# Layer-norm statistics split into finer steps and re-placed within the vector engine's attention loop

A Trainium2 kernel in raw Bass, reviewed for correctness before it was run.

## The reference

~~~python
import numpy as np
import jax
import jax.numpy as jnp
def _softmax(x, axis=-1):
    return jax.nn.softmax(x, axis=axis)
def _gelu(x):
    return jax.nn.gelu(x, approximate=True)
def _silu(x):
    return jax.nn.silu(x)
def _sigmoid(x):
    return jax.nn.sigmoid(x)
def _layernorm(x, axis=-1, eps=1e-05):
    m = jnp.mean(x, axis=axis, keepdims=True)
    v = jnp.var(x, axis=axis, keepdims=True)
    return (x - m) / jnp.sqrt(v + eps)
def _scatter_add(tgt, idx, src, axis=0):
    return tgt.at[idx].add(src)
def _segment_sum(src, seg, n):
    return jax.ops.segment_sum(src, seg, n)
kernel_name = 'mk_macaron_d1_jaxref_r8_7b8864'
def setup_inputs(seed: int=0):
    np.random.seed(seed)
    _w = jnp.asarray
    def _L0_attn_setup():
        import jax, jax.numpy as jnp
        import numpy as np
        B, S, E, H, G = (2, 256, 256, 16, 4)
        D = E // H
        key = jax.random.key(seed)
        ks = jax.random.split(key, 7)
        scale = 1.0 / np.sqrt(E)
        x = jax.random.normal(ks[0], (B, S, E), dtype=jnp.float32)
        Wq = jax.random.normal(ks[1], (H, E, D), dtype=jnp.float32) * scale
        bq = jax.random.normal(ks[2], (H, D), dtype=jnp.float32) * 0.02
        Wk = jax.random.normal(ks[3], (G, E, D), dtype=jnp.float32) * scale
        bk = jax.random.normal(ks[4], (G, D), dtype=jnp.float32) * 0.02
        Wv = jax.random.normal(ks[5], (G, E, D), dtype=jnp.float32) * scale
        bv = jax.random.normal(ks[6], (G, D), dtype=jnp.float32) * 0.02
        return {'x': x, 'Wq': Wq, 'bq': bq, 'Wk': Wk, 'bk': bk, 'Wv': Wv, 'bv': bv}
    _L0_attn_in = _L0_attn_setup()
    def _L0_ffn_setup():
        import jax, jax.numpy as jnp
        import numpy as np
        H, I, E = (256, 512, 8)
        B, S = (2, 256)
        key = jax.random.key(seed)
        ks = jax.random.split(key, 5)
        scale = 0.02
        return {'hidden_states': jax.random.normal(ks[0], (B, S, H), dtype=jnp.float32), 'router_w': jax.random.normal(ks[1], (H, E), dtype=jnp.float32) * scale, 'gate_w': jax.random.normal(ks[2], (E, H, I), dtype=jnp.float32) * scale, 'up_w': jax.random.normal(ks[3], (E, H, I), dtype=jnp.float32) * scale, 'down_w': jax.random.normal(ks[4], (E, I, H), dtype=jnp.float32) * scale}
    _L0_ffn_in = _L0_ffn_setup()
    _d = {'L0_attn_x': _L0_attn_in['x'], 'L0_attn_Wq': _L0_attn_in['Wq'], 'L0_attn_bq': _L0_attn_in['bq'], 'L0_attn_Wk': _L0_attn_in['Wk'], 'L0_attn_bk': _L0_attn_in['bk'], 'L0_attn_Wv': _L0_attn_in['Wv'], 'L0_attn_bv': _L0_attn_in['bv'], 'L0_ffn_router_w': _L0_ffn_in['router_w'], 'L0_ffn_gate_w': _L0_ffn_in['gate_w'], 'L0_ffn_up_w': _L0_ffn_in['up_w'], 'L0_ffn_down_w': _L0_ffn_in['down_w']}
    _x0 = _d['L0_attn_x']
    _d['L0_attn_x'] = jax.random.normal(jax.random.fold_in(jax.random.key(seed), 1), (8, 256, 256), dtype=_x0.dtype)
    del _x0
    return _d
def reference(L0_attn_x, L0_attn_Wq, L0_attn_bq, L0_attn_Wk, L0_attn_bk, L0_attn_Wv, L0_attn_bv, L0_ffn_router_w, L0_ffn_gate_w, L0_ffn_up_w, L0_ffn_down_w):
    def _L0_attn_ref(x, Wq, bq, Wk, bk, Wv, bv):
        import jax, jax.numpy as jnp
        import numpy as np
        B, S, E, H, G = (2, 256, 256, 16, 4)
        D = E // H
        h, e, d = Wq.shape
        g = Wk.shape[0]
        per = h // g
        s = x.shape[1]
        q = jnp.einsum('bse,hed->bhsd', x, Wq) + bq[None, :, None, :]
        kg = jnp.einsum('bse,ged->bgsd', x, Wk) + bk[None, :, None, :]
        vg = jnp.einsum('bse,ged->bgsd', x, Wv) + bv[None, :, None, :]
        k = jnp.repeat(kg, per, axis=1)
        v = jnp.repeat(vg, per, axis=1)
        scores = jnp.einsum('bhqd,bhkd->bhqk', q, k) * (1.0 / np.sqrt(d))
        causal = jnp.triu(jnp.ones((s, s), dtype=bool), k=1)
        scores = jnp.where(causal[None, None, :, :], -jnp.inf, scores)
        attn = jax.nn.softmax(scores, axis=-1)
        out = jnp.einsum('bhqk,bhkd->bhqd', attn, v)
        return out.transpose(0, 2, 1, 3).reshape(x.shape[0], s, h * d)
    def _L0_ffn_ref(hidden_states, router_w, gate_w, up_w, down_w):
        import jax, jax.numpy as jnp
        import numpy as np
        H, I, E = (256, 512, 8)
        B, S = (2, 256)
        hidden_shape = hidden_states.shape
        x = hidden_states.reshape(-1, hidden_shape[-1])
        route = jax.nn.sigmoid(x @ router_w)
        max_ind = jnp.argmax(route, axis=1)
        max_prob = jnp.take_along_axis(route, max_ind[:, None], axis=1)
        out = jnp.zeros_like(x)
        num_experts = gate_w.shape[0]
        for e in range(num_experts):
            mask = (max_ind == e)[:, None]
            h = jax.nn.silu(x @ gate_w[e]) * (x @ up_w[e])
            out = out + jnp.where(mask, h @ down_w[e], 0.0)
        out = out * max_prob
        return out.reshape(hidden_shape)
    x = L0_attn_x
    x = x + 0.5 * _L0_ffn_ref(_layernorm(x, axis=-1), L0_ffn_router_w, L0_ffn_gate_w, L0_ffn_up_w, L0_ffn_down_w)
    x = x + _L0_attn_ref(_layernorm(x, axis=-1), L0_attn_Wq, L0_attn_bq, L0_attn_Wk, L0_attn_bk, L0_attn_Wv, L0_attn_bv)
    x = x + 0.5 * _L0_ffn_ref(_layernorm(x, axis=-1), L0_ffn_router_w, L0_ffn_gate_w, L0_ffn_up_w, L0_ffn_down_w)
    return x
_drawn_inputs = setup_inputs
def setup_inputs(seed=0):
    import zlib
    import numpy as np
    out = dict(_drawn_inputs(seed))
    spreads = {}
    factors = {'L0_attn_bq': 8.0,
     'L0_attn_bk': 8.0,
     'L0_ffn_router_w': 4.376,
     'L0_ffn_gate_w': 4.08,
     'L0_ffn_up_w': 4.045,
     'L0_ffn_down_w': 4.043}
    for name, (base, spread) in spreads.items():
        noise = np.random.default_rng([zlib.crc32(name.encode()), seed]).standard_normal(out[name].shape)
        drawn = base * np.exp(spread * noise) if base else spread * noise
        out[name] = jnp.asarray(drawn.astype(out[name].dtype))
    for name, factor in factors.items():
        out[name] = (out[name] * factor).astype(out[name].dtype)
    return out
~~~

## The kernel before

This version passed the check below.

Parts that the change does not touch are left out, as marked.

~~~python
from contextlib import ExitStack, nullcontext
import concourse.bass as bass
import numpy as np
from concourse import mybir
F32 = mybir.dt.float32
BF16 = mybir.dt.bfloat16
I32 = mybir.dt.int32
ALU = mybir.AluOpType
ACT = mybir.ActivationFunctionType
AX = mybir.AxisListType
P = 128
B, S, H = 8, 256, 256
T = B * S
NT = T // P
C = H // P
TB = S // P
NE, I = 8, 512
IC = I // P
NS = NT + NE - 1
WE = 3 * C * I
NH, NG, D = 16, 4, 16
HG = NH // NG
PAD = 2 * T
EPS = 1e-5
RSQRT_MAGIC = float(0x5F3759DF)
NEG = -1e30
Q_PART = (0, 0, 0, 2, 1, 1)
K_PART = (2, 1, 0, 0, 0, 1)
KROWS = len(Q_PART) * D
LATE = 9
EARLY = NE // 2
XG, OB, QB, VB = 4, 4, 3, 4
CONST = {"ident": P, "c128": NS + 1, "desc": NE, "lower": NE * NE, "jrow": NS, "toks": NT * 2}
CONST_AT = dict(zip(CONST, np.cumsum([0] + list(CONST.values())[:-1]).tolist()))
CONST_N = sum(CONST.values())
CONSTB = {"identb": P, "before": P, "ones": P, "iota": P, "mask": HG * P}
CONSTB_AT = dict(zip(CONSTB, np.cumsum([0] + list(CONSTB.values())[:-1]).tolist()))
CONSTB_N = sum(CONSTB.values())
# ... lines 39 to 43 left out
def constants():
# ... lines 45 to 63 left out
    put(b, CONSTB_AT, "mask", np.tile(np.where(p[None, :] > p[:, None], NEG, 0.0), (1, HG)))
    return f, b
def macaron(nc, x, wq, bq, wk, bk, wv, bv, router, gate, up, down, constf, constb, zrow,
            out):
    with ExitStack() as ctx:
        def sb(name, shape, dt=F32):
            return ctx.enter_context(nc.sbuf_tensor(name, shape, dt))
        def sem(name):
            return ctx.enter_context(nc.semaphore(name))
        def dram(name, shape, dt=F32):
            return nc.dram_tensor(name, shape, dt).ap()
# ... lines 75 to 81 left out
        W = sb("W", [P, NE * WE])
        xt = sb("xt", [P, NT, H])
        xn = sb("xn", [P, 2, TB, H])
        xnT = sb("xnT", [P, 2, C, S])
# ... lines 86 to 95 left out
        cb = sb("cb", [P, CONSTB_N], BF16)
        bn = sb("bn", [P, NT, 6])
        mv = sb("mv", [P, NT, 2])
        ve = sb("ve", [P, NT])
# ... lines 100 to 121 left out
        J = sb("J", [P, NT, NS])
# ... lines 123 to 132 left out
        area = sb("area", [P, QB * (NH + NG) * S // 2])
        xn0 = area[:, 0:NT * H].rearrange("p (t f) -> p t f", t=NT)
        lgT = area[0:NE, NT * H:NT * H + T]
        def part(at, *shape):
            n = int(np.prod(shape))
            names = "abc"[:len(shape)]
            v = area[:, at:at + n]
            if len(shape) > 1:
                v = v.rearrange(f"p ({' '.join(names)}) -> p {' '.join(names)}",
                                **dict(zip(names, shape)))
            return v, at + n
        xg, used = part(0, XG, 2 * H)
        xT, used = part(used, 2, C, P)
        sil, used = part(used, 2, I)
        hh, used = part(used, 2, I)
        hT, used = part(used, 2, IC, P)
        ob, area_ffn = part(used, OB, H)
        q32 = sb("q32", [P, 2, S])
        qr = sb("qr", [P, 2, S])
        qp = sb("qp", [P, 3, 2, S], BF16)
        k32 = sb("k32", [NG * D, S])
        kr = sb("kr", [NG * D, S])
        kp = sb("kp", [NG * D, 3, S], BF16)
        half = QB * NH * S // 2
        Qs = area[:, 0:half].bitcast(BF16).rearrange("p (r h s) -> p r h s", r=QB, h=NH)
        Ks = area[:, half:].bitcast(BF16).rearrange("p (r h s) -> p r h s", r=QB, h=NG)
        V = sb("V", [P, VB, TB, NG, 2 * D])
        mxa = sb("mxa", [P, 2, TB, NH])
        nmx = sb("nmx", [P, TB, NH], BF16)
        mT = sb("mT", [NH, S], BF16)
        fin = sb("fin", [1, 2])
        PT = sb("PT", [P, 2, 3 * 512])
        OT = sb("OT", [P, 2, S])
        rc = sb("rc", [P, TB, HG])
        at = sb("at", [P, TB, HG * D])
        bank = [ctx.enter_context(nc.psum_tensor(f"bank{i}", [P, 512], F32)) for i in range(8)]
        bankm = bank[6][:, 0:P].bitcast(BF16)
        def cst(name):
            return cf[:, CONST_AT[name]:CONST_AT[name] + CONST[name]]
        def cstb(name):
            return cb[:, CONSTB_AT[name]:CONSTB_AT[name] + CONSTB[name]]
        ident, identb = cst("ident"), cstb("identb")
        rsf = rs[:].bitcast(F32)
        s_x = [sem(f"s_x{b}") for b in range(B)]
        s_cst = sem("s_cst")
        s_aw = sem("s_aw")
        s_w = [sem(f"s_w{i}") for i in range(NE // EARLY)]
        s_x2 = [sem(f"s_x2_{b}") for b in range(B)]
        s_const = sem("s_const")
        dve = sem("dve")
        pool = sem("pool")
        s_st = [sem(f"s_st{k}") for k in range(3)]
        s_rs = [sem(f"s_rs{k}") for k in range(3)]
        s_xn = [sem(f"s_xn{k}") for k in range(3)]
        s_xp = [sem(f"s_xp{k}") for k in range(3)]
        s_xs = [sem(f"s_xs{k}") for k in range(3)]
        s_row = [sem(f"s_row{l}") for l in range(2)]
        s_pace = sem("s_pace")
        s_lr = sem("s_lr")
        s_lt = sem("s_lt")
        s_lp = [sem(f"s_lp{l}") for l in range(2)]
        s_ls = [sem(f"s_ls{l}") for l in range(2)]
        s_ex = [sem(f"s_ex{l}") for l in range(2)]
        s_oh = [sem(f"s_oh{l}") for l in range(2)]
        s_rk = [sem(f"s_rk{l}") for l in range(2)]
        s_va = [sem(f"s_va{l}") for l in range(2)]
        s_jj = [sem(f"s_jj{l}") for l in range(2)]
        s_r5 = [sem(f"s_r5{l}") for l in range(2)]
        s_rj = [sem(f"s_rj{l}") for l in range(2)]
        s_sl = [sem(f"s_sl{l}") for l in range(2)]
        s_ix = [sem(f"s_ix{l}") for l in range(2)]
        f_g = [[sem(f"f_g{l}_{i}") for i in range(XG)] for l in range(2)]
        f_gx = [sem(f"f_gx{i}") for i in range(XG)]
        f_s = [[sem(f"f_s{l}_{i}") for i in range(OB)] for l in range(2)]
        f_xp = [sem(f"f_xp{l}") for l in range(2)]
        f_xs = [sem(f"f_xs{l}") for l in range(2)]
        f_gp = [sem(f"f_gp{l}") for l in range(2)]
        f_up = [sem(f"f_up{l}") for l in range(2)]
        f_si = [sem(f"f_si{l}") for l in range(2)]
        f_h = [sem(f"f_h{l}") for l in range(2)]
        f_hp = [sem(f"f_hp{l}") for l in range(2)]
        f_hs = [sem(f"f_hs{l}") for l in range(2)]
        f_y = [sem(f"f_y{l}") for l in range(2)]
        f_o = [sem(f"f_o{l}") for l in range(2)]
        a_q = sem("a_q")
        a_kv = sem("a_kv")
        a_q32 = sem("a_q32")
        a_k32 = sem("a_k32")
        a_v = sem("a_v")
        a_qh = sem("a_qh")
        a_qr = sem("a_qr")
        a_qm = sem("a_qm")
        a_ql = sem("a_ql")
        a_qd = sem("a_qd")
        a_qs = [sem(f"a_qs{i}") for i in range(QB)]
        a_a = sem("a_a")
        a_am = sem("a_am")
        a_nm = sem("a_nm")
        a_mp = sem("a_mp")
        a_md = sem("a_md")
        a_ms = sem("a_ms")
        a_mq = [sem(f"a_mq{i}") for i in range(QB)]
        a_st = sem("a_st")
        a_e = sem("a_e")
        a_pm = sem("a_pm")
        a_o = sem("a_o")
        a_os = sem("a_os")
        a_ot = sem("a_ot")
        a_x3 = sem("a_x3")
        s_fin = [sem(f"s_fin{l}") for l in range(2)]
        block = ctx.enter_context(nc.Block())
        LN_GROUPS = (((0, 1), (1, 3), (3, 5), (5, B)), ((0, 1), (1, 3), (3, 5)))
        def tiles(k, i):
            b0, b1 = LN_GROUPS[k][i]
            return TB * b0, TB * b1
        def ln_stats(k, b, seen):
            t0, t1 = tiles(k, b)
            for t in range(t0, t1):
                if t % TB == 0:
                    nc.vector.wait_ge((s_x, s_x2)[k][t // TB], 16)
                nc.vector.bn_stats(bn[:, t, :], xt[:, t, :]).then_inc(dve, 1)
            seen[0] += t1 - t0
            nc.vector.wait_ge(dve, seen[0])
            for t in range(t0, t1):
                nc.vector.bn_aggr(mv[:, t, :], bn[:, t, :]).then_inc(dve, 1)
            seen[0] += t1 - t0
            nc.vector.wait_ge(dve, seen[0])
            link(nc.vector.tensor_scalar(ve[:, t0:t1], mv[:, t0:t1, 1], EPS, None, ALU.add), seen)
            link(nc.vector.tensor_scalar(hv[:, t0:t1], ve[:, t0:t1].bitcast(I32), 1, None,
                                         ALU.arith_shift_right), seen)
            nc.vector.tensor_scalar(rs[:, t0:t1], hv[:, t0:t1], -1.0, RSQRT_MAGIC,
                                    ALU.mult, ALU.add).then_inc(s_st[k], 1)
        def link(ins, seen):
            seen[0] += 1
            ins.then_inc(dve, 1)
            nc.vector.wait_ge(dve, seen[0])
        def mark(ins, seen):
            seen[0] += 1
            ins.then_inc(dve, 1)
        def plink(ins, seen):
            seen[0] += 1
            ins.then_inc(pool, 1)
            nc.gpsimd.wait_ge(pool, seen[0])
        def newton(v, r, n, done, seen):
            for step in range(3):
                plink(nc.gpsimd.tensor_tensor(n, r, r, ALU.mult), seen)
                plink(nc.gpsimd.tensor_tensor(n, n, v, ALU.mult), seen)
                plink(nc.gpsimd.tensor_scalar(n, n, -0.5, 1.5, ALU.mult, ALU.add), seen)
                last = nc.gpsimd.tensor_tensor(r, r, n, ALU.mult)
                if step < 2:
                    plink(last, seen)
            last.then_inc(done, 1)
        def newton_dve(v, r, n, done, seen):
            for step in range(3):
                link(nc.vector.scalar_tensor_tensor(out=n, in0=r, scalar=-0.5, in1=r,
                                                    op0=ALU.mult, op1=ALU.mult), seen)
                link(nc.vector.tensor_tensor(n, n, v, ALU.mult), seen)
                last = nc.vector.scalar_tensor_tensor(out=r, in0=n, scalar=1.5, in1=r,
                                                      op0=ALU.add, op1=ALU.mult)
                if step < 2:
                    link(last, seen)
            last.then_inc(done, 1)
        def ln_newton(k, i, seen):
            t0, t1 = tiles(k, i)
            eng, steps = (nc.vector, newton_dve) if i == 0 else (nc.gpsimd, newton)
            eng.wait_ge(s_st[k], i + 1)
            steps(ve[:, t0:t1], rsf[:, t0:t1], nw[:, t0:t1], s_rs[k], seen)
        def of_round(a, b):
            a = a.rearrange("p (b t) -> p b t", t=TB)
            lo, hi = max(b - 1, 0), b + 5
            if b == 0:
                return a[:, hi:hi + 1]
            return a[:, lo:hi + 1:hi - lo] if hi < B else a[:, lo:lo + 1]
        def round_tiles(b):
            return ([TB * (b - 1) + i for i in range(TB)] if b >= 1 else []) + \
                   ([TB * (b + 5) + i for i in range(TB)] if b + 5 < B else [])
        def round_stats(b, seen):
            if b >= 1:
                nc.vector.wait_ge(a_x3, NG * b)
            if b + 5 < B:
                nc.vector.wait_ge(s_x2[b + 5], 16)
            for t in round_tiles(b):
                mark(nc.vector.bn_stats(bn[:, t, :], xt[:, t, :]), seen)
        def round_aggr(b, seen):
            nc.vector.wait_ge(dve, seen[0])
            for t in round_tiles(b):
                mark(nc.vector.bn_aggr(mv[:, t, :], bn[:, t, :]), seen)
        def round_eps(b, seen):
            nc.vector.wait_ge(dve, seen[0])
            mark(nc.vector.tensor_scalar(of_round(ve[:], b), of_round(mv[:, :, 1], b), EPS, None, ALU.add), seen)
        def round_half(b, seen):
            nc.vector.wait_ge(dve, seen[0])
            mark(nc.vector.tensor_scalar(of_round(hv[:], b), of_round(ve[:].bitcast(I32), b), 1, None,
                                         ALU.arith_shift_right), seen)
        def round_guess(b, seen):
            nc.vector.wait_ge(dve, seen[0])
            nc.vector.tensor_scalar(of_round(rs[:], b), of_round(hv[:], b), -1.0, RSQRT_MAGIC,
                                    ALU.mult, ALU.add).then_inc(s_st[2], 1)
        def round_newton(b, seen):
            eng, steps = (nc.vector, newton_dve) if b == B else (nc.gpsimd, newton)
            eng.wait_ge(s_st[2], b + 1)
            steps(of_round(ve[:], b), of_round(rsf, b), of_round(nw[:], b), s_rs[2], seen)
        def ln_apply(k, b):
            done, n = ((s_rs[0], 1 + (b >= 1) + (b >= 3) + (b >= 5)), (s_rs[1], 1 + (b >= 1) + (b >= 3)) if b < 5 else (s_rs[2], b - 4),
                       (s_rs[2], b + 2))[k]
            nc.vector.wait_ge(done, n)
            dst = (xn0[:, TB * b:TB * b + TB], xn[:, b % 2], xnr[:])[k]
            if k == 1 and b >= 2:
                nc.vector.wait_ge(s_xp[k], b - 1)
            if k == 2 and b >= 1:
                nc.vector.wait_ge(s_row[1], 32 * b)
                nc.vector.wait_ge(s_xp[k], b)
            for i in range(TB):
                t = TB * b + i
                nc.vector.tensor_scalar(dst[:, i, :], xt[:, t, :], mv[:, t, 0:1], rsf[:, t:t + 1],
                                        ALU.subtract, ALU.mult).then_inc(s_xn[k], 1)
        def ln_transpose(k, b, ps):
            src = (xn0[:, TB * b:TB * b + TB], xn[:, b % 2], xnr[:])[k]
            nc.tensor.wait_ge(s_xn[k], TB * (b + 1))
            o = ps[:].rearrange("p (c s) -> p c s", c=C)
            for i in range(TB):
                for c in range(C):
                    last = nc.tensor.transpose(o[:, c, i * P:(i + 1) * P],
                                               src[:, i, c * P:(c + 1) * P], ident)
            last.then_inc(s_xp[k], 1)
        def ln_evacuate(k, b, ps):
            nc.scalar.wait_ge(s_xp[k], b + 1)
            dst = xnT[:, b % 2] if k < 2 else xnrT[:]
            nc.scalar.copy(dst, ps[:].rearrange("p (c s) -> p c s", c=C)).then_inc(s_xs[k], 1)
        def logits(b, ps):
            src = xnrT[:]
            nc.tensor.wait_ge(s_xs[2], b + 1)
            for i in range(TB):
                for c in range(C):
                    last = nc.tensor.matmul(ps[:, i * NE:(i + 1) * NE], src[:, c, i * P:(i + 1) * P],
                                            wr[:, c, :], start=(c == 0), stop=(c == C - 1))
            last.then_inc(s_lp[1], 1)
        def logits_rows(b):
            nc.tensor.wait_ge(s_xs[0], b + 1)
            if b >= 2:
                nc.tensor.wait_ge(s_lt, b - 1)
            for c in range(C):
                last = nc.tensor.matmul(bank[4 + b % 2][0:NE, 0:S], wr[:, c, :], xnT[:, b % 2, c, :],
                                        start=(c == 0), stop=(c == C - 1))
            last.then_inc(s_lr, 1)
        def logits_rows_copy(b):
            nc.scalar.wait_ge(s_lr, b + 1)
            nc.scalar.copy(lgT[:, S * b:S * b + S], bank[4 + b % 2][0:NE, 0:S]).then_inc(s_lt, 1)
        def logits_turn():
            nc.tensor.wait_ge(s_lt, B)
            for t in range(NT):
                last = nc.tensor.transpose(bank[4][:, t * NE:(t + 1) * NE], lgT[:, t * P:(t + 1) * P],
                                           ident[0:NE, 0:NE])
            last.then_inc(s_lp[0], 1)
        def logits_copy(b, ps):
            nc.vector.wait_ge(s_lp[1], b + 1)
            nc.vector.tensor_copy(lg[:, TB * b:TB * b + TB, :],
                                  ps[:, 0:TB * NE].rearrange("p (t e) -> p t e", e=NE)).then_inc(s_ls[1], 1)
        def rows_written(eng, l):
            eng.wait_ge(s_row[l], 16 * (l + 1) * B)
        def write_rows(eng, l, b):
            k = 2 * l
            src = xn0[:, TB * b:TB * b + TB] if k == 0 else xnr[:]
            dst = (lnrows, rows)[l][S * b:S * b + S, :].rearrange("(t p) f -> p t f", p=P)
            eng.wait_ge(s_xn[k], TB * (b + 1))
            if l == 1:
                eng.dma_start(dst[:, :, 0:H], xt[:, TB * b:TB * b + TB, :]).then_inc(s_row[l], 16)
            eng.dma_start(dst[:, :, l * H:l * H + H], src).then_inc(s_row[l], 16)
        def slot_values(eng, l, t):
            h = NT // 2
            return eng.tensor_tensor(J5[:, t:t + h], J[:, t:t + h, :].unsqueeze(2).to_broadcast([P, h, 5, NS]),
                                     vals[:, t:t + h, :].unsqueeze(3).to_broadcast([P, h, 5, NS]), ALU.mult)
        def route_pool(l):
            nc.gpsimd.wait_ge(s_jj[l], 1)
            nc.gpsimd.wait_ge(s_va[l], 1)
            slot_values(nc.gpsimd, l, 0).then_inc(s_r5[l], 1)
        def route_dve(l, seen):
            v = nc.vector
            v.wait_ge(s_ex[l], 1)
            link(v.tensor_scalar(sg[:], sg[:], 1.0, None, ALU.add), seen)
            link(v.reciprocal(sg[:], sg[:]), seen)
            link(v.tensor_reduce(mx[:], sg[:], AX.X, ALU.max), seen)
            link(v.tensor_tensor(eq[:], sg[:], mx[:].unsqueeze(2).to_broadcast([P, NT, NE]), ALU.is_equal), seen)
            desc = cst("desc").unsqueeze(1).to_broadcast([P, NT, NE])
            link(v.tensor_tensor(eq[:], eq[:], desc, ALU.mult), seen)
            link(v.tensor_reduce(pm[:], eq[:], AX.X, ALU.max), seen)
            v.tensor_tensor(oh[:], desc, pm[:].unsqueeze(2).to_broadcast([P, NT, NE]),
                            ALU.is_equal).then_inc(s_oh[l], 1)
            link(v.tensor_copy(mh[:, :, 0], mx[:]), seen)
            link(v.tensor_tensor(mr[:], mx[:], mh[:, :, 0], ALU.subtract), seen)
            link(v.tensor_copy(mh[:, :, 1], mr[:]), seen)
            v.tensor_copy(vals[:, :, 0:2], cst("toks").rearrange("p (t k) -> p t k", k=2)).then_inc(dve, 1)
            v.tensor_copy(vals[:, :, 2:4], mh[:]).then_inc(dve, 1)
            seen[0] += 2
            v.tensor_tensor(vals[:, :, 4], mr[:], mh[:, :, 1], ALU.subtract).then_inc(s_va[l], 1)
            v.wait_ge(s_rk[l], 1)
            link(v.tensor_copy(tot[:], bank[4][:, P:P + NE]), seen)
# ... lines 430 to 605 left out
        def ffn_pe(l):
# ... lines 607 to 611 left out
            def step(j):
                if l == 0 and j < LATE:
                    pe.nop().then_inc(s_pace, 1)
                if l == 0 and j == LATE:
                    pe.wait_ge(s_w[1], 48 * EARLY)
                if j == 0:
# ... lines 618 to 623 left out
                for n in ([j + 1] if j + 1 < NT else []) + ([j + NS - NT + 1] if NT <= j + NS - NT + 1 < NS
                                                            and j < NT else []):
                    offs[n] = weights_at(n)
                if l == 0 and j + 1 < LATE:
                    other_experts(offs[j + 1])
                if j == 0:
# ... lines 630 to 766 left out
        def a_max_pe(m, u):
            pe = nc.tensor
            b, g = divmod(m, NG)
            r = b % QB
            if g == 0 and u == 0:
                pe.wait_ge(a_qs[r], 48 * (b // QB + 1) - 16)
            n = 3 * m + u
# ... lines 774 to 820 left out
        def a_scores(n, u):
            pe = nc.tensor
            b, g = divmod(n, NG)
            r = b % QB
            if g == 0 and u == 0:
                pe.wait_ge(a_mq[r], 16 * (b // QB + 1))
            if n >= 1:
# ... lines 828 to 837 left out
        def a_exp(n, u):
            a = nc.scalar
            a.wait_ge(a_st, 3 * n + u + 1)
            if u == 0 and n >= 2:
                a.wait_ge(a_o, n - 1)
            a.activation(PT[:, n % 2, u * 512:(u + 1) * 512], bank[u][:], ACT.Exp,
# ... lines 844 to 873 left out
        def a_heads_pe(n):
            pe = nc.tensor
            pe.wait_ge(a_os, n + 1)
            if n >= 1:
                pe.wait_ge(a_x3, n)
            for i in range(TB):
                last = pe.transpose(bank[7][:, i * P:(i + 1) * P], OT[:, n % 2, i * P:(i + 1) * P], ident)
            last.then_inc(a_ot, 1)
        heads = bank[7][:, 0:S].rearrange("p (t h d) -> p t h d", t=TB, h=HG)
        def a_heads_sum(n, seen):
            nc.vector.wait_ge(a_ot, n + 1)
            mark(nc.vector.reciprocal(rc[:], heads[:, :, :, D]), seen)
        def a_heads_div(n, seen):
            nc.vector.wait_ge(dve, seen[0])
            mark(nc.vector.tensor_tensor(at[:].rearrange("p t (h d) -> p t h d", h=HG), heads[:, :, :, 0:D],
                                         rc[:].unsqueeze(3).to_broadcast([P, TB, HG, D]), ALU.mult), seen)
        def a_heads_add(n, seen):
            b, g = divmod(n, NG)
            nc.vector.wait_ge(dve, seen[0])
            xs = xt[:, TB * b:TB * b + TB, HG * D * g:HG * D * (g + 1)]
            nc.vector.tensor_tensor(xs, xs, at[:], ALU.add).then_inc(a_x3, 1)
        PRO_T = (bank[6], bank[0], bank[6], bank[6])
        PRO_Q = (bank[7], bank[1], bank[7])
        PRO_KV = (bank[5], bank[2], bank[5])
        @block.sync
        def _(sp):
            for b in range(B):
                sp.dma_start(xt[:, TB * b:TB * b + TB, :],
                             x[S * b:S * b + S, :].rearrange("(t p) f -> p t f", p=P)).then_inc(s_x[b], 16)
            def load_expert(e):
# ... lines 904 to 924 left out
            for b in range(B):
                sp.dma_start(xt[:, TB * b:TB * b + TB, :],
                             x2d[S * b:S * b + S, :].rearrange("(t p) f -> p t f", p=P)).then_inc(s_x2[b], 16)
            for b in range(3):
                a_stack(sp, b)
# ... lines 930 to 947 left out
            nc.gpsimd.memset(area[KROWS:P, area_ffn:], 0.0).then_inc(s_const, 1)
            p.wait_ge(s_const, 3)
            nc.gpsimd.memset(Ks[KROWS:KROWS + 1], 1.0).then_inc(s_const, 1)
            p.wait_ge(s_const, 4)
            ffn_pool(0)
            for i in range(1, len(LN_GROUPS[1])):
                ln_newton(1, i, seen)
            p.wait_ge(s_rs[1], len(LN_GROUPS[1]))
            nc.gpsimd.memset(area[KROWS:P, 0:area_ffn], 0.0).then_inc(s_const, 1)
            a_mask(0)
            for n in range(NG * B):
                if n + 1 < NG * B:
                    a_mask(n + 1)
                if n % NG == 3:
                    round_newton(n // NG, seen)
            ffn_pool(1)
        @block.scalar
        def _(a):
            for dst, src in ((cf[:], constf), (wr[:], router.rearrange("(c p) e -> p c e", p=P)),
                             (cb[:], constb)):
                a.dma_start(dst, src).then_inc(s_cst, 16)
            for b in range(B):
                if b >= 2:
                    a.wait_ge(s_lr, b - 1)
                ln_evacuate(0, b, bank[6 + b % 2])
                if b >= 1:
                    logits_rows_copy(b - 1)
            logits_rows_copy(B - 1)
            route_act(0)
            ffn_act(0)
            ln_evacuate(1, 0, PRO_T[0])
            ln_evacuate(1, 1, PRO_T[1])
            for b in range(3):
                a_split_act(b, PRO_Q[b])
                a_split_act2(b)
                if b < 2:
                    ln_evacuate(1, b + 2, PRO_T[b + 2])
                a_split_act3(b)
            for u in range(3):
                a_exp(0, u)
            for n in range(NG * B):
                b, g = divmod(n, NG)
                more = n + 1 < NG * B
                prep = b + 3 < B
                if more:
                    a_exp(n + 1, 0)
                if prep and g == 1:
                    a_split_act2(b + 3)
                if prep and g == 2:
                    a_split_act3(b + 3)
                if more:
                    a_exp(n + 1, 1)
                    a_exp(n + 1, 2)
                if g == 2 and b >= 2:
                    ln_evacuate(2, b - 2, bank[6])
                    write_rows(a, 1, b - 2)
                a_values_copy(n)
                if prep and g == 0:
                    a_split_act(b + 3)
                if g == 3 and b + 4 < B:
                    ln_evacuate(1, b + 4, bank[6])
            ln_evacuate(2, B - 2, bank[6])
            write_rows(a, 1, B - 2)
            ln_evacuate(2, B - 1, bank[6])
            write_rows(a, 1, B - 1)
            route_act(1)
            ffn_act(1)
        @block.vector
        def _(v):
            seen = [0]
            ln_stats(0, 0, seen)
            ln_newton(0, 0, seen)
            for i in range(1, len(LN_GROUPS[0]) + 1):
                if i < len(LN_GROUPS[0]):
                    ln_stats(0, i, seen)
                for b in range(*LN_GROUPS[0][i - 1]):
                    ln_apply(0, b)
            v.wait_ge(s_lp[0], 1)
            v.tensor_copy(lg[:], bank[4][:, 0:NT * NE].rearrange("p (t e) -> p t e", e=NE)).then_inc(s_ls[0], B)
            v.wait_ge(s_cst, 16 * 3)
            route_dve(0, seen)
            ffn_dve(0)
            ln_stats(1, 0, seen)
            ln_newton(1, 0, seen)
            ln_stats(1, 1, seen)
            ln_apply(1, 0)
            ln_stats(1, 2, seen)
            ln_apply(1, 1)
            v.wait_ge(s_const, 4)
            for b in range(2):
                a_split_dve(b, PRO_KV[b])
                ln_apply(1, b + 2)
                a_split_dve2(b)
                a_split_dve3(b)
            a_split_dve(2, PRO_KV[2])
            for m in range(NG + 3):
                for u in range(3):
                    a_max_dve(m, u)
                if m == 0:
                    a_split_dve2(2)
                if m == 1:
                    a_split_dve3(2)
                if m == NG - 1:
                    a_neg_dve(0)
                if m == NG:
                    a_neg_copy(0)
            for n in range(NG * B):
                b, g = divmod(n, NG)
                m = n + NG + 3
                more = m < NG * B
                prep = b + 3 < B
                if g == 1 and prep:
                    a_split_dve(b + 3)
                if n >= 2:
                    a_heads_sum(n - 2, seen)
                if more:
                    a_max_dve(m, 0)
                if n >= 2:
                    a_heads_div(n - 2, seen)
                if g == 1 and b >= 2:
                    ln_apply(2, b - 2)
                if g == 1 and b + 1 < B:
                    a_neg_copy(b + 1)
                if g == 2:
                    round_aggr(b, seen)
                if g == 2:
                    round_eps(b, seen)
                if more:
                    a_max_dve(m, 1)
                if n >= 2:
                    a_heads_add(n - 2, seen)
                if g == 2:
                    round_half(b, seen)
                if g == 1 and prep:
                    a_split_dve2(b + 3)
                if g == 2 and prep:
                    a_split_dve3(b + 3)
                if more:
                    a_max_dve(m, 2)
                if g == 0 and b + 1 < B:
                    a_neg_dve(b + 1)
                if g == 1:
                    round_stats(b, seen)
                if g == 2:
                    round_guess(b, seen)
                if g == 2 and b + 4 < B:
                    ln_apply(1, b + 4)
                if g == 3 and b >= 2:
                    logits_copy(b - 2, bank[6])
            for n in (NG * B - 2, NG * B - 1):
                if n == NG * B - 1:
                    ln_apply(2, B - 2)
                a_heads_sum(n, seen)
                a_heads_div(n, seen)
                a_heads_add(n, seen)
            round_stats(B, seen)
            round_aggr(B, seen)
            round_eps(B, seen)
            round_half(B, seen)
            round_guess(B, seen)
            round_newton(B, seen)
            logits_copy(B - 2, bank[6])
            ln_apply(2, B - 1)
            logits_copy(B - 1, bank[6])
            route_dve(1, seen)
            ffn_dve(1)
        @block.tensor
        def _(pe):
            pe.wait_ge(s_cst, 16 * 3)
            for b in range(B):
                if b >= 2:
                    pe.wait_ge(s_xs[0], b - 1)
                ln_transpose(0, b, bank[6 + b % 2])
                if b >= 1:
                    logits_rows(b - 1)
            logits_rows(B - 1)
            logits_turn()
            pe.wait_ge(s_ls[0], B)
            route_pe(0)
            pe.wait_ge(s_w[0], 48 * EARLY)
            ffn_pe(0)
            pe.wait_ge(s_aw, 16 * 6)
            pe.wait_ge(s_fin[0], 1)
            ln_transpose(1, 0, PRO_T[0])
            ln_transpose(1, 1, PRO_T[1])
            for b in range(3):
                if b == 2:
                    pe.wait_ge(a_q32, 1)
                    pe.wait_ge(a_v, 1)
                    pe.wait_ge(a_k32, 1)
                a_proj_q(b, PRO_Q[b])
                a_proj_kv(b, PRO_KV[b])
                if b < 2:
                    if b == 0:
                        pe.wait_ge(s_xs[1], 1)
                    else:
                        pe.wait_ge(s_xs[1], 3)
                    ln_transpose(1, b + 2, PRO_T[b + 2])
            pe.wait_ge(s_const, 5)
            for m in range(NG + 3):
                for u in range(3):
                    a_max_pe(m, u)
                if m == NG - 1:
                    pe.wait_ge(s_xs[1], 4)
                    a_neg_pe(0)
            for u in range(3):
                a_scores(0, u)
            for n in range(NG * B):
                b, g = divmod(n, NG)
                m = n + NG + 3
                if n + 1 < NG * B:
                    a_scores(n + 1, 0)
                if m < NG * B:
                    a_max_pe(m, 0)
                if n + 1 < NG * B:
                    a_scores(n + 1, 1)
                if g == 1:
                    if b >= 3:
                        pe.wait_ge(s_ls[1], b - 2)
                    pe.wait_ge(a_v, min(b + 4, B))
                    pe.wait_ge(a_k32, min(b + 4, B))
                    if b + 1 < B:
                        a_neg_pe(b + 1)
                if g == 2 and b >= 2:
                    pe.wait_ge(a_ms, min(b + 2, B))
                    if b >= 3:
                        pe.wait_ge(s_ls[1], b - 2)
                    ln_transpose(2, b - 2, bank[6])
                if g == 3 and b >= 2:
                    logits(b - 2, bank[6])
                if m < NG * B:
                    a_max_pe(m, 1)
                if n + 1 < NG * B:
                    a_scores(n + 1, 2)
                a_values(n)
                if m < NG * B:
                    a_max_pe(m, 2)
                if g == 0 and b + 3 < B:
                    if n >= 2:
                        pe.wait_ge(a_x3, n - 1)
                    a_proj_q(b + 3)
                    a_proj_kv(b + 3)
                if n >= 1:
                    pe.wait_ge(a_q32, min(b + 4, B))
                    a_heads_pe(n - 1)
                if g == 3 and b + 4 < B:
                    pe.wait_ge(a_ms, b + 2)
                    if b >= 2:
                        pe.wait_ge(s_ls[1], b - 1)
                    ln_transpose(1, b + 4, bank[6])
            a_heads_pe(NG * B - 1)
            pe.wait_ge(s_ls[1], B - 2)
            ln_transpose(2, B - 2, bank[6])
            logits(B - 2, bank[6])
            pe.wait_ge(s_ls[1], B - 1)
            ln_transpose(2, B - 1, bank[6])
            logits(B - 1, bank[6])
            pe.wait_ge(s_ls[1], B)
            route_pe(1)
            ffn_pe(1)
def kernel(**inputs):
    import concourse.bacc as bacc
    from concourse.bass_utils import run_bass_kernel_spmd
    a = {k: np.asarray(v) for k, v in inputs.items()}
    cf, cbf = constants()
    import ml_dtypes
    by_head = lambda w: np.ascontiguousarray(w.transpose(1, 0, 2).reshape(H, -1))
    wq = a["L0_attn_Wq"].reshape(NH // 2, 2, H, D).transpose(2, 1, 3, 0).reshape(H, -1)
    bq = a["L0_attn_bq"].reshape(NH // 2, 2, D).transpose(1, 2, 0).reshape(2, P)
    arrays = {
        "x": a["L0_attn_x"].reshape(T, H),
# ... lines 1219 to 1230 left out
    args = [nc.dram_tensor(n, v.shape, mybir.dt.from_np(v.dtype), kind="ExternalInput").ap()
            for n, v in arrays.items()]
    out = nc.dram_tensor("out", (T, H), F32, kind="ExternalOutput").ap()
# ... lines 1234 to 1237 left out
~~~

## The change

The change breaks the layer-norm statistics into smaller pieces so that VectorE work can fill gaps elsewhere. `ln_stats` is divided into `ln_sums` (the `bn_stats` passes and their input waits) and a remainder that aggregates and forms the reciprocal-square-root guess. `round_stats` is divided into a part for blocks about to enter attention and a part for blocks that have just left it. In the attention loop these pieces and two `ln_apply` calls move to other trips, so that waits on other engines should already be met when VectorE reaches them.

~~~diff
--- before.py
+++ after.py
@@ -244,15 +244,17 @@
         LN_GROUPS = (((0, 1), (1, 3), (3, 5), (5, B)), ((0, 1), (1, 3), (3, 5)))
         def tiles(k, i):
             b0, b1 = LN_GROUPS[k][i]
             return TB * b0, TB * b1
-        def ln_stats(k, b, seen):
-            t0, t1 = tiles(k, b)
+        def ln_sums(k, i, seen):
+            t0, t1 = tiles(k, i)
             for t in range(t0, t1):
                 if t % TB == 0:
                     nc.vector.wait_ge((s_x, s_x2)[k][t // TB], 16)
                 nc.vector.bn_stats(bn[:, t, :], xt[:, t, :]).then_inc(dve, 1)
-            seen[0] += t1 - t0
+                seen[0] += 1
+        def ln_stats(k, i, seen):
+            t0, t1 = tiles(k, i)
             nc.vector.wait_ge(dve, seen[0])
             for t in range(t0, t1):
                 nc.vector.bn_aggr(mv[:, t, :], bn[:, t, :]).then_inc(dve, 1)
             seen[0] += t1 - t0
@@ -305,14 +307,15 @@
             return a[:, lo:hi + 1:hi - lo] if hi < B else a[:, lo:lo + 1]
         def round_tiles(b):
             return ([TB * (b - 1) + i for i in range(TB)] if b >= 1 else []) + \
                    ([TB * (b + 5) + i for i in range(TB)] if b + 5 < B else [])
-        def round_stats(b, seen):
-            if b >= 1:
-                nc.vector.wait_ge(a_x3, NG * b)
-            if b + 5 < B:
-                nc.vector.wait_ge(s_x2[b + 5], 16)
-            for t in round_tiles(b):
+        def round_stats_next(b, seen):
+            nc.vector.wait_ge(s_x2[b + 5], 16)
+            for t in range(TB * (b + 5), TB * (b + 6)):
+                mark(nc.vector.bn_stats(bn[:, t, :], xt[:, t, :]), seen)
+        def round_stats_done(b, seen):
+            nc.vector.wait_ge(a_x3, NG * b)
+            for t in range(TB * (b - 1), TB * b):
                 mark(nc.vector.bn_stats(bn[:, t, :], xt[:, t, :]), seen)
         def round_aggr(b, seen):
             nc.vector.wait_ge(dve, seen[0])
             for t in round_tiles(b):
@@ -1059,49 +1062,51 @@
                 if g == 1 and prep:
                     a_split_dve(b + 3)
                 if n >= 2:
                     a_heads_sum(n - 2, seen)
+                if g == 3 and b + 4 < B:
+                    ln_apply(1, b + 4)
                 if more:
                     a_max_dve(m, 0)
                 if n >= 2:
                     a_heads_div(n - 2, seen)
-                if g == 1 and b >= 2:
-                    ln_apply(2, b - 2)
+                if g == 2 and b >= 1:
+                    round_stats_done(b, seen)
                 if g == 1 and b + 1 < B:
                     a_neg_copy(b + 1)
-                if g == 2:
-                    round_aggr(b, seen)
-                if g == 2:
-                    round_eps(b, seen)
                 if more:
                     a_max_dve(m, 1)
                 if n >= 2:
                     a_heads_add(n - 2, seen)
                 if g == 2:
-                    round_half(b, seen)
+                    round_aggr(b, seen)
                 if g == 1 and prep:
                     a_split_dve2(b + 3)
                 if g == 2 and prep:
                     a_split_dve3(b + 3)
+                if g == 2:
+                    round_eps(b, seen)
                 if more:
                     a_max_dve(m, 2)
+                if g == 2:
+                    round_half(b, seen)
                 if g == 0 and b + 1 < B:
                     a_neg_dve(b + 1)
-                if g == 1:
-                    round_stats(b, seen)
+                if g == 0 and b + 5 < B:
+                    round_stats_next(b, seen)
+                if g == 0 and b >= 2:
+                    ln_apply(2, b - 2)
                 if g == 2:
                     round_guess(b, seen)
-                if g == 2 and b + 4 < B:
-                    ln_apply(1, b + 4)
                 if g == 3 and b >= 2:
                     logits_copy(b - 2, bank[6])
             for n in (NG * B - 2, NG * B - 1):
                 if n == NG * B - 1:
                     ln_apply(2, B - 2)
                 a_heads_sum(n, seen)
                 a_heads_div(n, seen)
                 a_heads_add(n, seen)
-            round_stats(B, seen)
+            round_stats_done(B, seen)
             round_aggr(B, seen)
             round_eps(B, seen)
             round_half(B, seen)
             round_guess(B, seen)
~~~

## The check

The check is the build for the chip, then a run in the instruction-level simulator with its race detector on. The run must end, and the outputs must be finite and agree with the reference within bounds. The ways it can end:

A. it passes
B. a data race: two accesses to the same memory (SBUF, PSUM or DRAM) that nothing orders, a PSUM bank conflict among them
C. a semaphore race: a wait that different increments can meet, or an increment or clear that is not ordered with a wait and can change what the wait sees
D. deadlock or hang: instructions wait on each other for ever, whether the build finds the cycle, the simulator stops, or the run times out
E. NaN or inf turns up in an output or on the way
F. wrong values: finite, but they differ from the reference by more than the check allows
G. a read of memory that was never written or still holds another tile's data, or an access out of bounds
H. the build refuses the kernel: no space, an operand or instruction that the hardware rules do not allow, or a check of the builder such as low-precision accumulation
I. the chip stops the program with an error

## The review, before the run

**Least trusted: the prologue, `bn` and `ln_sums`.** After the change, `ln_stats` opens with `nc.vector.wait_ge(dve, seen[0])` and goes straight to `nc.vector.bn_aggr(mv[:, t, :], bn[:, t, :])`. The `bn_stats` writes and the waits on `s_x` / `s_x2` now live only in `ln_sums`, so something must call `ln_sums`.

The VectorE stream still begins `ln_stats(0, 0, seen)`, `ln_newton(0, 0, seen)`, then `ln_stats(0, i, seen)`. Later come `ln_stats(1, 0, seen)`, `(1, 1)` and `(1, 2)`. None of these lines is in the diff.

The hunk offsets agree. The first hunk adds two lines and the second adds one, and the third starts at 1059 → 1062, exactly +3. No call was inserted between them, and omitted parts are unchanged. `ln_sums` is defined and never called.

Tracing trip 0:
- `seen = [0]`, so the first wait is `dve >= 0` and passes at once.
- `tiles(0, 0)` is (0, 2), so `bn_aggr` reads `bn[:, 0, :]` and `bn[:, 1, :]`.
- The other writers of `bn` are `round_stats_next` and `round_stats_done`, both in or after the attention loop. The earliest is `round_stats_next(0)`, on tiles 10 and 11.
- All 16 tiles of layer 0 are therefore aggregated from bytes nobody wrote. The simulator fills them with NaN.

The semaphore counts hide this. The `seen` increments moved together with the `bn_stats` increments, so `dve` stays balanced and nothing hangs.

**Second consequence: `xt`.** `ln_apply(0, b)` reads `xt[:, t, :]` after waiting only on `s_rs[0]`. VectorE's wait on the load was the `s_x` wait inside the `bn_stats` loop. Without it, the read is unordered against the SP load of `x`. The same holds for `s_x2` on blocks 0 to 3 before `ln_apply(1, ...)`. This is a real data race, but it comes later in the stream than the first `bn_aggr`.

**Attention loop, checked and found sound:**
- `round_stats_next(b)` runs at g=0 for b=0..2 and waits for `s_x2[b + 5]`. It covers blocks 5, 6 and 7, the second half of `round_tiles`.
- `round_stats_done(b)` at n=4b+2 waits for `a_x3 >= 4b`. `a_heads_add(n - 2)` has by then been issued through head group 4b-1, which gives exactly 4b increments, so there is no self-wait. The tail call with b=B needs 32 and follows the last add.
- `round_aggr`, `round_eps`, `round_half` and `round_guess` stay in this order within g=2. Each waits for `dve` at the current `seen[0]`, and both stats parts use `mark`.
- `ln_apply(1, b + 4)` moves to the start of n=4b+3. It needs `s_rs[2] >= b` for b>=1, and rounds 0..b-1 were guessed in earlier trips. PE's matching `ln_transpose(1, b + 4, bank[6])` is at the end of that same trip. The `s_xp[1] >= b + 3` wait protects the two-deep `xn`.
- `ln_apply(2, b - 2)` moves to the end of n=4b and needs `s_rs[2] >= b`. Pool runs `round_newton(b - 1)` at its n=4b-1, after `a_mask(4b)`. ACT issues the exponentials for 4b in its trip 4b-1, so no visible cycle returns to this VectorE point.
- Its `xnr` reuse waits are `s_row[1] >= 32 * (b - 2)` and `s_xp[2] >= b - 2`. Both come from trip 4(b-1)+2, which is earlier.
- `logits_copy` order, bank 6 use and the PE waits are unchanged. No shape or dtype changes.

The moved loop work is sound, but the prologue reads statistics that are never produced. The remaining doubt is the label. The unwritten read may be reported as the NaN it yields, or the `xt` race may be reported first.

Chances: A 2%, B 12%, C 1%, D 2%, E 30%, F 2%, G 49%, H 1%, I 1%.

Forecast: G.

## The result

The version read memory that it had not written, or went out of bounds.

~~~text
RuntimeError: Attempt to read data for sbuf tensor bn (id: 21) accessed memory that's uninitialized
~~~

## The repair

A later version passed the same check. Against the failing version:

~~~diff
--- before.py
+++ after.py
@@ -239,25 +239,23 @@
         a_os = sem("a_os")
         a_ot = sem("a_ot")
         a_x3 = sem("a_x3")
         s_fin = [sem(f"s_fin{l}") for l in range(2)]
         block = ctx.enter_context(nc.Block())
         LN_GROUPS = (((0, 1), (1, 3), (3, 5), (5, B)), ((0, 1), (1, 3), (3, 5)))
         def tiles(k, i):
             b0, b1 = LN_GROUPS[k][i]
             return TB * b0, TB * b1
-        def ln_sums(k, i, seen):
-            t0, t1 = tiles(k, i)
-            for t in range(t0, t1):
-                if t % TB == 0:
-                    nc.vector.wait_ge((s_x, s_x2)[k][t // TB], 16)
-                nc.vector.bn_stats(bn[:, t, :], xt[:, t, :]).then_inc(dve, 1)
-                seen[0] += 1
+        def ln_sums(k, t, seen):
+            if t % TB == 0:
+                nc.vector.wait_ge((s_x, s_x2)[k][t // TB], 16)
+            nc.vector.bn_stats(bn[:, t, :], xt[:, t, :]).then_inc(dve, 1)
+            seen[0] += 1
         def ln_stats(k, i, seen):
             t0, t1 = tiles(k, i)
             nc.vector.wait_ge(dve, seen[0])
             for t in range(t0, t1):
                 nc.vector.bn_aggr(mv[:, t, :], bn[:, t, :]).then_inc(dve, 1)
             seen[0] += t1 - t0
             nc.vector.wait_ge(dve, seen[0])
             link(nc.vector.tensor_scalar(ve[:, t0:t1], mv[:, t0:t1, 1], EPS, None, ALU.add), seen)
             link(nc.vector.tensor_scalar(hv[:, t0:t1], ve[:, t0:t1].bitcast(I32), 1, None,
@@ -278,33 +276,45 @@
         def newton(v, r, n, done, seen):
             for step in range(3):
                 plink(nc.gpsimd.tensor_tensor(n, r, r, ALU.mult), seen)
                 plink(nc.gpsimd.tensor_tensor(n, n, v, ALU.mult), seen)
                 plink(nc.gpsimd.tensor_scalar(n, n, -0.5, 1.5, ALU.mult, ALU.add), seen)
                 last = nc.gpsimd.tensor_tensor(r, r, n, ALU.mult)
                 if step < 2:
                     plink(last, seen)
             last.then_inc(done, 1)
-        def newton_dve(v, r, n, done, seen):
+        def newton_dve(v, r, n, done, seen, k=0, beside=()):
+            tile = iter(beside)
+            def then(ins):
+                ins.then_inc(dve, 1)
+                seen[0] += 1
+                written = seen[0]
+                t = next(tile, None)
+                if t is not None:
+                    ln_sums(k, t, seen)
+                nc.vector.wait_ge(dve, written)
             for step in range(3):
-                link(nc.vector.scalar_tensor_tensor(out=n, in0=r, scalar=-0.5, in1=r,
-                                                    op0=ALU.mult, op1=ALU.mult), seen)
-                link(nc.vector.tensor_tensor(n, n, v, ALU.mult), seen)
+                then(nc.vector.scalar_tensor_tensor(out=n, in0=r, scalar=-0.5, in1=r,
+                                                    op0=ALU.mult, op1=ALU.mult))
+                then(nc.vector.tensor_tensor(n, n, v, ALU.mult))
                 last = nc.vector.scalar_tensor_tensor(out=r, in0=n, scalar=1.5, in1=r,
                                                       op0=ALU.add, op1=ALU.mult)
                 if step < 2:
-                    link(last, seen)
+                    then(last)
             last.then_inc(done, 1)
         def ln_newton(k, i, seen):
             t0, t1 = tiles(k, i)
-            eng, steps = (nc.vector, newton_dve) if i == 0 else (nc.gpsimd, newton)
-            eng.wait_ge(s_st[k], i + 1)
-            steps(ve[:, t0:t1], rsf[:, t0:t1], nw[:, t0:t1], s_rs[k], seen)
+            v, r, n = ve[:, t0:t1], rsf[:, t0:t1], nw[:, t0:t1]
+            (nc.gpsimd if i else nc.vector).wait_ge(s_st[k], i + 1)
+            if i:
+                newton(v, r, n, s_rs[k], seen)
+            else:
+                newton_dve(v, r, n, s_rs[k], seen, k, range(*tiles(k, 1)))
         def of_round(a, b):
             a = a.rearrange("p (b t) -> p b t", t=TB)
             lo, hi = max(b - 1, 0), b + 5
             if b == 0:
                 return a[:, hi:hi + 1]
             return a[:, lo:hi + 1:hi - lo] if hi < B else a[:, lo:lo + 1]
         def round_tiles(b):
             return ([TB * (b - 1) + i for i in range(TB)] if b >= 1 else []) + \
                    ([TB * (b + 5) + i for i in range(TB)] if b + 5 < B else [])
@@ -1012,34 +1022,43 @@
             ln_evacuate(2, B - 2, bank[6])
             write_rows(a, 1, B - 2)
             ln_evacuate(2, B - 1, bank[6])
             write_rows(a, 1, B - 1)
             route_act(1)
             ffn_act(1)
         @block.vector
         def _(v):
             seen = [0]
+            for t in range(*tiles(0, 0)):
+                ln_sums(0, t, seen)
             ln_stats(0, 0, seen)
             ln_newton(0, 0, seen)
             for i in range(1, len(LN_GROUPS[0]) + 1):
                 if i < len(LN_GROUPS[0]):
                     ln_stats(0, i, seen)
                 for b in range(*LN_GROUPS[0][i - 1]):
                     ln_apply(0, b)
+                if i + 1 < len(LN_GROUPS[0]):
+                    for t in range(*tiles(0, i + 1)):
+                        ln_sums(0, t, seen)
             v.wait_ge(s_lp[0], 1)
             v.tensor_copy(lg[:], bank[4][:, 0:NT * NE].rearrange("p (t e) -> p t e", e=NE)).then_inc(s_ls[0], B)
             v.wait_ge(s_cst, 16 * 3)
             route_dve(0, seen)
             ffn_dve(0)
+            for t in range(*tiles(1, 0)):
+                ln_sums(1, t, seen)
             ln_stats(1, 0, seen)
             ln_newton(1, 0, seen)
             ln_stats(1, 1, seen)
             ln_apply(1, 0)
+            for t in range(*tiles(1, 2)):
+                ln_sums(1, t, seen)
             ln_stats(1, 2, seen)
             ln_apply(1, 1)
             v.wait_ge(s_const, 4)
             for b in range(2):
                 a_split_dve(b, PRO_KV[b])
                 ln_apply(1, b + 2)
                 a_split_dve2(b)
                 a_split_dve3(b)
             a_split_dve(2, PRO_KV[2])
~~~

## Which parts matter

Each of these was run through the same check:

- only the part of the repair at lines 1028 to 1028 (from `v.wait_ge(s_lp[0], 1)`) of the failing version: was refused by the build ("IndexError: tuple index out of range /   line 1018, in macaron: @block.vector /   line 1030, in _: ln_sums(0, t, seen)")
- only the part of the repair at lines 1033 to 1037 (from `ln_stats(1, 0, seen)`) of the failing version: was refused by the build ("IndexError: tuple index out of range /   line 1018, in macaron: @block.vector /   line 1040, in _: ln_sums(1, t, seen)")
- the repair without its part at lines 248 to 254 (from `def ln_sums(k, i, seen):`) of the failing version: was refused by the build ("IndexError: tuple index out of range /   line 304, in newton_dve: then(last) /   line 295, in then: ln_sums(k, t, seen)")
- the repair without its part at lines 1033 to 1037 (from `ln_stats(1, 0, seen)`) of the failing version: failed with a data race ("RaceCondition: Single-core race (core 0) / READ(xt) without proper synchronization with prior op WRITE(xt) that updates s_x2_3 to 16, but this READ only waited on s_x2_3 >= 0. The prior op is SDMA packets on HWDGE queue of SP (qSPDynamicHW) engines 0,1,2,3,4,5,6,7,8,9,10,11,12,13,14,15 (#49 on engine 0). / Prior Instruction I-115 :  SP DMACopy out=[dt.float32@xt_set+1536:[[4096, 128], [256, 2], [1, 256]]] in=[dt.float32@x2d_set+196608:[[256, 128], [32768, 2], [1, 256]]] queue=qSPDynamicHW mode=Copy oob_is_err=True cce_op=AluOpType.bypass single_packet=Fa")
- only the part of the repair at lines 248 to 254 (from `def ln_sums(k, i, seen):`) of the failing version: read memory that it had not written, or went out of bounds, as before
- only the part of the repair at lines 287 to 291 (from `def newton_dve(v, r, n, done, seen):`) of the failing version: read memory that it had not written, or went out of bounds, as before

## Why

**The fault.** The change took the `bn_stats` loop and its `s_x` / `s_x2` waits out of `ln_stats` and put them in a new function, `ln_sums`. No line of the failing version calls `ln_sums`. The VectorE stream still opens with the same calls, which now lead to:

- `seen = [0]`
- `ln_stats(0, 0, seen)`
- `nc.vector.wait_ge(dve, seen[0])`, which is `dve >= 0` and passes at once
- `nc.vector.bn_aggr(mv[:, t, :], bn[:, t, :])` for t = 0, since `tiles(0, 0)` is (0, 2)

Nothing has written `bn` by then. Its only other writers in the printed code are `round_stats_next` and `round_stats_done`, which run in or after the attention loop. The simulator therefore stops with "Attempt to read data for sbuf tensor bn (id: 21) accessed memory that's uninitialized". The message gives no instruction. The `bn_aggr` on tile 0 is the first read of `bn` in VectorE's printed code order.

No wait hung, because `seen[0] += 1` moved into `ln_sums` together with `.then_inc(dve, 1)`. The count and the increments vanished together, so the remaining `dve` waits stay satisfiable.

**What the repair does.** It calls `ln_sums`, now per tile, once for every tile that `ln_stats` aggregates:

- `tiles(0, 0)` and `tiles(1, 0)`: directly before their `ln_stats`.
- `tiles(k, 1)`, four tiles: through `beside` in `newton_dve`. `then` runs 3 + 3 + 2 = 8 times, so all four are consumed.
- `tiles(0, 2)` and `tiles(0, 3)`: in the loop, when i is 1 and 2.
- `tiles(1, 2)`: before `ln_stats(1, 2, seen)`.

This is a cure. It restores the producer of `bn` and also VectorE's wait on the load of `xt`.

**What the partial runs decide.** Only the new signature, or only the first part of the `newton_dve` rewrite, still read unwritten memory. Neither adds a tile to sum.

The three IndexErrors are mismatches between per-tile calls and the old `ln_sums(k, i, seen)`, which indexes `LN_GROUPS[k]`. In the repair without the new signature, `then` passes t = 2, then 3, then 4. `LN_GROUPS[0]` has four entries, so the third call, `then(last)`, fails. These runs say nothing about the memory fault.

The repair without its calls for `tiles(1, 0)` and `tiles(1, 2)` gave a race on `xt`: "this READ only waited on s_x2_3 >= 0". The write is at offset 1536 = 6 × 256, so tile 6, block 3. By then layer 0 had written `bn`, so nothing was unwritten. The missing `s_x2` wait became the first complaint. The first printed VectorE read of block 3 after the reload is `ln_apply(1, 3)`.

**What has nothing to do with it.** The repair leaves the moved calls in the attention loop, and the `round_stats_next` / `round_stats_done` split, as they were. That version passes.

Placing the sums between Newton steps is a choice of position. A plainer repair would keep `ln_sums(k, i, seen)` and call it before each of the seven `ln_stats` calls; not run.

**Not settled.** The race message names block 3 and not block 0, whose own `s_x2` wait was missing too. The waits on `s_x2[1]` and `s_x2[2]` that remained beside `newton_dve` may have counted as covering block 0 on the same queue, but no run shows it. Whether the failing version would next have reported the `s_x` race on layer 0 was not run either.

## On a chip

It would do harm on a chip: by the code, `bn_aggr` would take its statistics from whatever bytes `bn` held, and the normalisations with k = 0, and with k = 1 on blocks 0 to 4, would use them. The missing waits would also let `ln_apply` read `xt` before its load had landed, since the Trainium skill's page "DMA: Bandwidth & Descriptors" makes the full completion semaphore the sign that data has arrived. No chip run is shown.

## The review in hindsight

The review named the fault and the letter. The deciding step was to ask who now writes `bn`, and to search for a caller: "`ln_sums` is defined and never called." It closed the loophole of an unseen insertion with the hunk offsets, where 1059 → 1062 is exactly the +3 of the first two hunks. It then traced `wait_ge(dve, 0)` into the first `bn_aggr`.

It also said why no hang would give the fault away, since the `seen` increments moved along with the `bn_stats` increments. Its second finding, the lost `s_x2` wait before `ln_apply(1, ...)` on blocks 0 to 3, was borne out for block 3 by the repair run without its calls for `tiles(1, 0)` and `tiles(1, 2)`.

Its clearance of the attention loop held, as the passing version keeps that loop. It gave NaN 30% beside 49% for the unwritten read. The run stopped at the read itself.

## What to carry to other kernels

When a function is split in two, search for a call of each half at every place where the whole was called, and list the writers of each buffer that the remaining half reads. A counter that moves together with its increments stays balanced when both go missing, so a clean semaphore count does not show that the producer runs. Check which waits left with the moved code: a wait on a load may also have been the only thing ordering later readers of the same buffer.
